# A change to a kernel

A Trainium2 kernel in raw Bass. Each change is traced through the code before it is run; then its result is given, and at the end why.

## The inputs

The reference program's inputs, by name, type and shape:

~~~text
L0_attn_x: float32 [8, 512, 128]
L0_attn_w_qkv: float32 [128, 3072]
L0_attn_w_out: float32 [1024, 128]
L0_attn_b_out: float32 [128]
L0_attn_ln_gamma: float32 [128]
L0_attn_ln_beta: float32 [128]
L0_ffn_gate_w: float32 [8, 128]
L0_ffn_w_up: float32 [8, 256, 128]
L0_ffn_w_down: float32 [8, 128, 256]
L0_ffn_expert_bias: float32 [8]
L1_attn_W_qkv: float32 [128, 3072]
L1_attn_b_qkv: float32 [3072]
L1_attn_W_out: float32 [1024, 128]
L1_attn_b_out: float32 [128]
L1_ffn_router_w: float32 [8, 128]
L1_ffn_wg: float32 [8, 128, 512]
L1_ffn_wu: float32 [8, 128, 512]
L1_ffn_wd: float32 [8, 512, 128]
~~~

## The kernel

This version passes the check below. Parts that the changes do not touch are left out, as marked.

~~~python
import numpy as np
import concourse.bass as bass
from concourse import mybir
from contextlib import ExitStack
P = 128
DIM = 128
BATCHES = 8
SEQ = 512
TILES_B = SEQ // P
TILES = BATCHES * TILES_B
INNER = 1024
GROUPS = INNER // P
N_GROUPS = BATCHES * GROUPS
EXPERTS = 8
TOP_K = 2
# ... lines 16 to 18 left out
CAP = int(1.25 * BATCHES * SEQ / EXPERTS)
SLOTS = EXPERTS * CAP
SLOT_TILES = CAP // P
SLOT_ROWS = SLOTS // P
# ... lines 23 to 26 left out
TOP_BIT = 29
OUTSIDE = P
HEADS = (4, 2)
WIDTH = (32, 64)
# ... lines 31 to 40 stand in the diff
C_IDENT = 0
C_BEFORE = C_IDENT + P
C_LOWER = C_BEFORE + P
C_SLOT0 = C_LOWER + EXPERTS * EXPERTS
# ... lines 45 to 58 left out
def program_order():
    order, streams = [], []
    def stream(part, at, calls, steps, start, end):
        streams.append((part, at, calls, steps, start, end))
    def flush():
        events = []
        for i, (part, at, calls, steps, start, end) in enumerate(streams):
# ... lines 66 to 69 left out
        events.sort(key=lambda e: e[:2])
        order.extend((part, *at) for _, _, part, at in events)
        streams.clear()
    def experts0(s, at, routed):
        stream("load0", (s,), 2, 2, at - 1, at + 0.9)
# ... lines 75 to 83 stand in the diff
        def queue(part, numbers, calls, steps, n):
            start, end = WHEN[l][part]
            stream(part, numbers, calls, steps, at + n + start, at + n + end)
        for n in range(N_GROUPS):
            b, g = divmod(n, GROUPS)
            queue("last", (l, n), 2, 2, n)
            queue("project", (l, n), 3, 3, n)
            queue("maxima", (l, n), heads * TILES_B, heads * TILES_B, n)
            queue("rows", (l, n), 1, 1, n)
            queue("probs", (l, n), (heads + 1) * TILES_B - 1, (heads + 1) * TILES_B, n)
# ... lines 94 to 106 stand in the diff
    experts0(1, at + N_GROUPS + OUT_OF_ATTENTION, True)
    flush()
    order.append(("experts1", 0))
    stream("fold", (), 1, 1, -GROUPS, -GROUPS)
    attention(1, 0)
# ... lines 112 to 117 stand in the diff
    def __init__(self, places):
        self.places = list(places)
        self.busy = set()
        self.at, self.nth, self.number, self.former, self.current = {}, {}, {}, {}, {}
    def take(self, key):
        place = next(p for p in self.places if p not in self.busy)
        self.places.remove(place)
        self.places.append(place)
        self.busy.add(place)
        self.at[key] = place
        self.number[key] = len(self.number)
        self.former[key] = self.current.get(place)
        self.nth[key] = self.nth[self.former[key]] + 1 if self.former[key] else 0
        self.current[place] = key
    def give(self, key):
        self.busy.remove(self.at[key])
class Engine:
    def __init__(self, queue):
        self.queue = queue
        self.seen = {}
    def wait_ge(self, semaphore, value):
        if self.seen.get(semaphore.name, 0) < value:
            self.queue.wait_ge(semaphore, value)
            self.seen[semaphore.name] = value
class Plan:
    def __init__(self, order):
        self.scores, self.probs = Ring((0, 1, 5)), Ring((2, 3))
        self.mixed, self.other = Ring((4,)), Ring((6, 7))
# ... lines 146 to 152 stand in the diff
        self.nth = {k: n for r in rings for k, n in r.nth.items()}
# ... lines 154 to 160 stand in the diff
        ring.take(key)
        ring.give(key)
    def normalise(self, key):
        self.moments.take(key)
        yield
        self.moments.give(key)
        self.xn.take(key)
        yield
# ... lines 169 to 184 stand in the diff
    def compute0(self, s, b):
        def up(e):
            for c in range(2):
                self.once(self.scores, ("up", s, b, e, c))
        up(0)
        yield
        for e in range(EXPERTS):
# ... lines 192 to 194 left out
            self.once(self.probs, ("down", s, b, e))
            yield
    def project(self, l, n):
        for w in "qkv":
            self.once(self.other, (w, l, n))
            if w == "v" and n % GROUPS == GROUPS - 1:
                self.xt.give(("a", l, n // GROUPS))
            yield
    def maxima(self, l, n):
        for i in range(HEADS[l] * TILES_B):
            self.once(self.scores, ("score", l, n, i))
            yield
    def rows(self, l, n):
        self.once(self.other, ("top", l, n))
# ... lines 209 to 218 left out
    def last(self, l, n):
        yield
        self.mixed.give(("o", l, n))
        yield
    def mix(self, l, n):
        dn, turned, back = ("dn", l, n), ("turned", l, n), ("back", l, n)
        self.other.take(dn)
        yield
        if l == 0:
            self.other.give(dn)
            yield
            self.other.take(turned)
            yield
            self.other.give(turned)
            yield
            self.other.take(back)
            yield
            self.other.give(back)
            yield
        else:
            for _ in range(TILES_B):
                yield
            self.other.give(dn)
            yield
    def out(self, l, b):
        self.other.take(("out", l, b))
        for _ in range(8):
# ... lines 246 to 256 stand in the diff
        yield
    def experts1(self, s):
        self.once(self.other, ("weights", s))
        for bit in range(TOP_BIT, -1, -1):
            self.once(self.other, ("reach", s, bit))
        self.once(self.other, ("threshold", s))
        self.once(self.probs, ("inside", s))
        self.once(self.probs, ("totals", s))
        self.once(self.other, ("tokens", s))
        def turn(e):
            for part in range(2):
                self.once(self.other, ("rows", s, e, part))
        turn(0)
        for e in range(EXPERTS):
            for f in range(HID1 // P):
                for half in range(2):
                    self.once(self.scores, ("gate", s, e, f, half))
                    self.once(self.probs, ("wide", s, e, f, half))
            if e + 1 < EXPERTS:
                turn(e + 1)
            self.once(self.mixed, ("narrow", s, e, 0))
            self.once(self.probs, ("narrow", s, e, 1))
        yield
def play(order, parts):
    under_way = {}
    for part, *numbers in order:
# ... lines 283 to 287 left out
def build(nc, x, w_qkv0, w_out0, b_out0, gamma0, beta0, gate0, up0, down0, bias0,
# ... lines 289 to 297 left out
    T_, S_, V_, G_, Y_ = nc.tensor, nc.scalar, nc.vector, nc.gpsimd, nc.sync
    order = program_order()
    plan = Plan(order)
    bank, nth, fills = plan.bank, plan.nth, plan.fills
    with ExitStack() as ctx:
        def sb(name, shape, dt=fp32):
            return ctx.enter_context(nc.sbuf_tensor(name, shape, dt))
        def sem(name):
            return ctx.enter_context(nc.semaphore(name))
        def sems(name, n):
            return [sem(f"{name}{i}") for i in range(n)]
        X = sb("X", [P, TILES, DIM])
        cst = sb("cst", [P, C_WIDTH])
        ident = cst[:, C_IDENT:C_BEFORE]
        before = cst[:, C_BEFORE:C_LOWER]
# ... lines 313 to 323 left out
        rows = sb("rows", [P, 4, DIM])
# ... lines 325 to 343 left out
        N_VALUES = 4
# ... lines 345 to 421 left out
        psum = ctx.enter_context(nc.psum_tensor("psum", [P, 8, 512], fp32))
        tokens = nc.dram_tensor("tokens", (TILES * P, DIM), fp32, kind="Internal").ap()
        slots_out = nc.dram_tensor("slots_out", (SLOTS, DIM), fp32, kind="Internal").ap()
# ... lines 425 to 430 left out
        weighed = sem("weighed")
        step_done = sem("step_done")
        constants_set = sem("constants_set")
        var_ready = sem("var_ready")
        x_low, up_low = sem("x_low"), sem("up_low")
        ones_set = sem("ones_set")
        weights_low = sem("weights_low")
        collected = sem("collected")
        searching = sem("searching")
        hot = sem("hot")
        routed = sem("routed")
        hot_used = sem("hot_used")
        high = sem("high")
        x_high, up_high = sem("x_high"), sem("up_high")
        squared = sem("squared")
        max_high = sem("max_high")
        spread = sem("spread")
        logits_exp = sem("logits_exp")
        rows_high = sem("rows_high")
        weights_high = sem("weights_high")
        normed = sem("normed")
# ... lines 452 to 459 stand in the diff
        got_up, got_down, got_qkv = sem("got_up"), sem("got_down"), sem("got_qkv")
        stacked = sems("stacked", N_STACK)
        max_rows = sems("max_rows", N_STACK)
        tokens_stored = sems("tokens_stored", 2)
# ... lines 464 to 466 left out
        stored = sem("stored")
        N_SMALL = 9
        def written(key):
            return filled[bank[key]], fills[key]
        def read(key):
            return released[bank[key]], nth[key] + 1
        def free(key):
            return (released[bank[key]], nth[key]) if nth[key] else None
# ... lines 475 to 487 left out
        for key, slot in plan.xn.at.items():
# ... lines 489 to 533 left out
        def _(queue):
            pe = Engine(queue)
            def place(key):
                if free(key):
                    pe.wait_ge(*free(key))
                return psum[:, bank[key], :], filled[bank[key]]
            def three_products(out_ap, weights, moving):
                for i, (w, m) in enumerate(((0, 0), (0, 1), (1, 0))):
                    ins = T_.matmul(out_ap, weights[w], moving[m], start=i == 0, stop=i == 2)
                return ins
            def turn(out_ap, tiles):
                for t, tile in enumerate(tiles):
                    ins = T_.matmul(out_ap[:, t * P:(t + 1) * P], tile, ident, is_transpose=True)
                return ins
# ... lines 548 to 553 left out
            def logits(key, weights):
                i = plan.xt.at[key]
                pe.wait_ge(*read(("norm", key)))
                pe.wait_ge(got_small, 16 * N_SMALL)
                bk, done = place(("logit", key))
                for t in range(TILES_B):
                    ins = T_.matmul(bk[:, t * EXPERTS:(t + 1) * EXPERTS], xT[i][:, t * P:(t + 1) * P], weights,
                                    start=True, stop=True)
                ins.then_inc(done, 1)
            def prepare0(s, b):
# ... lines 564 to 575 stand in the diff
                yield
                yield
                turn_rows_of(("a", l, b))
                yield
            def compute0(s, b):
                halves_x = stack[X_STACK[s]][:, b % 2, 0:2, :]
                def up(e):
                    for c in range(2):
                        col = (e * 2 + c) * P
                        pe.wait_ge(up_low, s * UP0 // SEQ + col // SEQ + 1)
                        pe.wait_ge(x_low, s * BATCHES + b + 1)
# ... lines 587 to 589 left out
                def down(e):
                    h = hid0[s][(b * EXPERTS + e) % 3]
                    pe.wait_ge(squared, ((s * BATCHES + b) * EXPERTS + e) * 2 + 2)
# ... lines 593 to 595 left out
                    for t in range(TILES_B):
                        for c in range(2):
                            ins = T_.matmul(bk[:, t * P:(t + 1) * P], h[:, c, t * P:(t + 1) * P], w[:, c, :],
                                            start=c == 0, stop=c == 1)
                    ins.then_inc(done, 1)
# ... lines 601 to 608 left out
            def project(l, n):
# ... lines 610 to 612 left out
                pe.wait_ge(*read(("norm", ("a", l, b))))
# ... lines 614 to 619 left out
                for t in range(TILES_B):
                    ins = T_.matmul(bk[:, t * P:(t + 1) * P], columns[:, t * P:(t + 1) * P],
                                    wqkv[:, 2 * INNER + g * P:2 * INNER + (g + 1) * P], start=True, stop=True)
                ins.then_inc(done, 1)
                yield
            def product(l, bk, st, side, h, cols, with_max):
                for r, (_, plain, full, slot) in enumerate(PARTS[l]):
                    k = full if with_max else plain
                    ins = T_.matmul(bk, st[0:k, side, slot + h, cols], st[0:k, 1 - side, slot + h, :],
# ... lines 629 to 639 left out
            def rows_of_maxima(l, n):
                n_top = HEADS[l] * TILES_B
                pe.wait_ge(*read(("score", l, n, n_top - 1)))
# ... lines 643 to 645 left out
            def weigh(l, n, kt):
                width = WIDTH[l]
                pe.wait_ge(*read(("prob", l, n, kt, HEADS[l] - 1)))
                pe.wait_ge(*read(("v", l, n)))
                if kt == 0 and free(("o", l, n)):
                    pe.wait_ge(*free(("o", l, n)))
                bk = psum[:, bank["o", l, n], :]
                for h in range(HEADS[l]):
                    c = slice(width * h, width * (h + 1))
                    ins = T_.matmul(bk[c, :], values[n % N_VALUES][:, kt, c],
                                    prob[l][(n * TILES_B + kt) % N_PROB][:, h, :],
                                    start=kt == 0, stop=kt == TILES_B - 1, tile_position=(0, width * h))
                ins.then_inc(weighed, 1)
# ... lines 659 to 675 left out
            def mix(l, n):
# ... lines 677 to 680 left out
                for h in range(HEADS[l]):
                    ins = T_.matmul(bk[width * h:width * (h + 1), :], ones[:, 0:width], total[l][i][:, h, :],
                                    start=True, stop=True, tile_position=(0, width * h))
                ins.then_inc(done, 1)
# ... lines 685 to 689 left out
                pe.wait_ge(*read(("dn", l, n)))
# ... lines 691 to 698 left out
            def project_out(l, b):
# ... lines 700 to 702 left out
                for t in range(TILES_B):
                    for g in range(GROUPS):
                        ins = T_.matmul(bk[:, t * P:(t + 1) * P], mixed[l][:, g, t * P:(t + 1) * P], wout[:, g, :],
                                        start=g == 0, stop=g == GROUPS - 1)
                        if g == GROUPS - 1 and t == TILES_B - 1:
                            ins.then_inc(done, 1)
                        if g % 4 == 3:
                            yield
            def fold():
# ... lines 712 to 714 left out
                for g in range(GROUPS):
                    ins = T_.matmul(bk[:, 0:DIM], bv[:, g:g + 1].to_broadcast([P, P]), wout[:, g, :],
                                    start=g == 0, stop=g == GROUPS - 1)
                ins.then_inc(done, 1)
                yield
            def search(s):
                pe.wait_ge(routed, (s + 1) * BATCHES)
# ... lines 722 to 732 left out
            def positions(s):
# ... lines 734 to 741 left out
                for j in range(n_all):
                    if j % step == 0:
                        pe.wait_ge(hot, (s * n_all + j) // step + 1)
                    ins = T_.matmul(bk[:, 0:2 * SLOT_ROWS], within_hot[j // step % 2][:, j % step, :],
                                    row_hot[:, j, :, :].rearrange("p x r -> p (x r)"), start=j == 0, stop=j == n_all - 1)
                    if j == n_all - 1:
                        ins.then_inc(done, 1)
                    elif j % step == step - 1:
                        ins.then_inc(hot_used, 1)
# ... lines 751 to 756 left out
            def experts1(s):
# ... lines 758 to 760 left out
                for e in range(EXPERTS):
# ... lines 762 to 764 left out
                    pe.wait_ge(*read(("rows", s, e, 1)))
# ... lines 766 to 777 left out
                    pe.wait_ge(*read(("wide", s, e, HID1 // P - 1, 1)))
                    pe.wait_ge(*experts_in(down_in, s, e, 16))
                    for part, (lo, hi) in enumerate(((0, 4), (4, SLOT_TILES))):
                        bk, done = place(("narrow", s, e, part))
                        for t in range(lo, hi):
                            for f in range(HID1 // P):
                                ins = T_.matmul(bk[:, (t - lo) * P:(t - lo + 1) * P], h[:, f, t * P:(t + 1) * P],
                                                wd[:, i, f, :], start=f == 0, stop=f == HID1 // P - 1)
                        ins.then_inc(done, 1)
                yield
            play(order, dict(prepare0=prepare0, route=route, ahead=ahead, compute0=compute0, project=project,
                             maxima=maxima, rows=rows_of_maxima, probs=probabilities, last=last_tile, mix=mix,
                             out=project_out, fold=fold, experts1=experts1))
        @block.scalar
        def _(queue):
            act = Engine(queue)
            def fill_xt(key):
                i = plan.xt.at[key]
                if plan.xt.former[key]:
                    for event in xt_free(plan.xt.former[key]):
                        act.wait_ge(*event)
                act.wait_ge(*written(("norm", key)))
                S_.activation(xT[i][:, :], psum[:, bank["norm", key], :], ACT.Copy).then_inc(
                    released[bank["norm", key]], 1)
            def standardise(key, to, sources, semaphore):
                i = plan.moments.at[key]
                act.wait_ge(rstd_ready, plan.moments.number[key] + 1)
                for t in range(TILES_B):
                    ins = S_.activation(to[:, t, :], sources[t], ACT.Identity, bias=shift[i][:, t:t + 1],
                                        scale=rstd[i][:, t:t + 1])
                ins.then_inc(semaphore, 1)
            def normalise(key, b):
                yield
                old = plan.xn.former[key]
                if old:
                    act.wait_ge(*written(("norm", old)))
                    if old in stores:
# ... lines 815 to 825 stand in the diff
                if s:
                    act.wait_ge(*last_product(UP_STACK[s]))
                for c in range(0, UP0, SEQ):
                    cols = slice(c, c + SEQ)
                    S_.activation(up_halves[s][:, 0, cols], weights0[s][0][:, cols], ACT.Copy).then_inc(up_high, 1)
                yield
            def prepare0(s, b):
                g, key = b % 2, ("f", s, b)
                yield from normalise(key, b)
                fill_xt(key)
                act.wait_ge(*read(("norm", key)))
                if b >= 2:
                    act.wait_ge(*written(("up", s, b - 2, EXPERTS - 1, 1)))
# ... lines 839 to 844 stand in the diff
                elif s:
                    act.wait_ge(*read(("down", 0, BATCHES - 2 + b, EXPERTS - 1)))
                bk = bank["logit", key]
                S_.activation(gate_score[g][:, :, :], psum[:, bk, 0:TILES_B * EXPERTS].rearrange(
                    "p (t e) -> p t e", t=TILES_B), ACT.Sigmoid).then_inc(released[bk], 1)
                yield
# ... lines 851 to 856 stand in the diff
            def ahead(l, b):
                yield from normalise(("a", l, b), b)
                fill_xt(("a", l, b))
                yield
            def compute0(s, b):
                def up(e):
                    n = (s * BATCHES + b) * EXPERTS + e
                    h = hid0[s][(b * EXPERTS + e) % 3]
                    for c in range(2):
                        key = ("up", s, b, e, c)
                        part = h[:, c, :]
                        if c == 0:
# ... lines 869 to 875 left out
                            S_.activation(part, psum[:, bank[key], :], ACT.Relu).then_inc(released[bank[key]], 1)
                        act.wait_ge(*read(key))
# ... lines 878 to 885 left out
            def project(l, n):
                b, g = divmod(n, GROUPS)
                hv = halves[n % 2]
                for which, (w, hi) in enumerate((("q", QH), ("k", KH))):
# ... lines 890 to 892 left out
                    elif l:
                        act.wait_ge(*read(("narrow", 0, EXPERTS - 1, 1)))
                    act.wait_ge(*written(key))
                    if l:
                        act.wait_ge(got_small, 16 * N_SMALL)
                        bias = bqk[:, which * GROUPS + g:which * GROUPS + g + 1]
                        S_.activation(hv[:, hi, :], psum[:, bank[key], :], ACT.Identity, bias=bias).then_inc(high, 1)
                    else:
                        S_.activation(hv[:, hi, :], psum[:, bank[key], :], ACT.Copy).then_inc(high, 1)
# ... lines 902 to 911 left out
            def rows_of_maxima(l, n):
# ... lines 913 to 918 left out
                S_.activation(mh[i][0:n_top, :], psum[0:n_top, bank[key], 0:P], ACT.Copy, scale=-1.0).then_inc(max_high, 1)
# ... lines 920 to 938 left out
            def last_tile(l, n):
# ... lines 940 to 946 left out
                S_.activation(weighted[l][n % 2], psum[:, bk, :], ACT.Copy).then_inc(released[bk], 1)
                yield
            def mix(l, n):
# ... lines 950 to 957 left out
                S_.activation(r, psum[:, bank[key], :], ACT.Copy).then_inc(released[bank[key]], 1)
# ... lines 959 to 961 left out
                act.wait_ge(*read(("turned", l, n)))
# ... lines 963 to 966 left out
            def experts1(s):
# ... lines 968 to 990 left out
                for e in range(EXPERTS):
                    i = e % 2
                    for f in range(HID1 // P):
                        for half in range(2):
                            at = (e * HID1 // P + f) * 2 + half
                            key = ("gate", s, e, f, half)
                            if at >= 3:
                                old = divmod(at - 3, 2 * HID1 // P)
                                act.wait_ge(*read(("wide", s, old[0], *divmod(old[1], 2))))
# ... lines 1000 to 1002 left out
                            S_.activation(gated[at % 3], psum[:, bank[key], 0:HALF_CAP], ACT.Silu).then_inc(
# ... lines 1004 to 1010 left out
                    for part, (lo, hi) in enumerate(((0, 4), (4, SLOT_TILES))):
                        key = ("narrow", s, e, part)
                        act.wait_ge(*written(key))
                        S_.activation(rows_out[i][:, lo:hi, :], psum[:, bank[key], 0:(hi - lo) * P].rearrange(
                            "p (t d) -> p t d", d=DIM), ACT.Copy).then_inc(released[bank[key]], 1)
# ... lines 1016 to 1022 stand in the diff
            counts = {}
            def tick(ins, semaphore=step_done):
                ins.then_inc(semaphore, 1)
                counts[semaphore.name] = counts.get(semaphore.name, 0) + 1
                return semaphore, counts[semaphore.name]
            def give(ins, key):
                ins.then_inc(released[bank[key]], 1)
                return read(key)
            x_done = [(got_x[b], 16) for b in range(BATCHES)]
            latest = {}
            def moments(key, sources):
                i = plan.moments.at[key]
                if plan.moments.former[key]:
                    dve.wait_ge(*standardised(plan.moments.former[key]))
                st = [tick(V_.bn_stats(stats[i][:, t, :], sources[t])) for t in range(TILES_B)]
                for t in range(TILES_B):
                    dve.wait_ge(*st[t])
                    ins = V_.bn_aggr(mv[i][:, t, :], stats[i][:, t, :])
                    tick(ins, var_ready if t == TILES_B - 1 else step_done)
            def normalise(key, b):
                dve.wait_ge(*x_done[b])
                moments(key, [X[:, b * TILES_B + t, :] for t in range(TILES_B)])
                yield
                yield
            def ranks(value, rank):
                wide = [P, TILES_B, EXPERTS, EXPERTS]
                vj = value.unsqueeze(2).to_broadcast(wide)
                ve = value.unsqueeze(3).to_broadcast(wide)
                if "ranks" in latest:
                    dve.wait_ge(*latest["ranks"])
# ... lines 1053 to 1056 left out
                c = tick(V_.tensor_tensor(equal[:, :, :, :], equal[:, :, :, :], lower.to_broadcast(wide), ALU.mult))
                dve.wait_ge(*a)
                dve.wait_ge(*c)
                c = tick(V_.tensor_tensor(beats[:, :, :, :], beats[:, :, :, :], equal[:, :, :, :], ALU.add))
                dve.wait_ge(*c)
                latest["ranks"] = tick(V_.tensor_reduce(rank, beats[:, :, :, :], AX.X, ALU.add))
                return latest["ranks"]
            def load0(s):
                yield
                for j, c in enumerate(range(0, UP0, SEQ)):
# ... lines 1067 to 1072 left out
            def prepare0(s, b):
                g, key = b % 2, ("f", s, b)
                yield from normalise(key, b)
                hx = stack[X_STACK[s]]
# ... lines 1077 to 1091 stand in the diff
                dve.wait_ge(*v)
                weight_done[s, b] = tick(V_.scalar_tensor_tensor(out=weight, in0=value, scalar=0.5, in1=value,
                                                                 op0=ALU.mult, op1=ALU.mult))
                yield
            def compute0(s, b):
                weight = gate_weight[b % 2]
                def up(e):
# ... lines 1099 to 1107 left out
                    give(V_.tensor_scalar(hid0[s][at % 3][:, 1, :], psum[:, bank[key], :], 0.0, None, ALU.max), key)
                def down(e):
# ... lines 1110 to 1112 left out
                    dve.wait_ge(*x_done[b])
                    for t in range(TILES_B):
                        tile = b * TILES_B + t
                        ins = V_.scalar_tensor_tensor(
                            out=X[:, tile, :], in0=psum[:, bank[key], t * P:(t + 1) * P], scalar=weight[:, t, e:e + 1],
                            in1=X[:, tile, :], op0=ALU.mult, op1=ALU.add)
                        x_done[b] = give(ins, key) if t == TILES_B - 1 else tick(ins)
# ... lines 1120 to 1162 left out
            def rows_of_maxima(l, n):
# ... lines 1164 to 1171 left out
            def mix(l, n):
# ... lines 1173 to 1175 left out
                if l == 0:
# ... lines 1177 to 1182 left out
                    give(V_.reciprocal(recips[i][:, :, :], psum[:, bank[turned], :].rearrange(
# ... lines 1184 to 1186 left out
                else:
                    dve.wait_ge(*written(key))
                    for q in range(TILES_B):
                        c = slice(q * P, (q + 1) * P)
                        done = tick(V_.reciprocal(psum[:, bank[key], c], psum[:, bank[key], c]))
# ... lines 1192 to 1196 left out
                dve.wait_ge(*read(("o", l, n)))
                if l == 0:
                    back = ("back", l, n)
                    dve.wait_ge(*written(back))
                    give(V_.tensor_tensor(mixed[l][:, g, :], weighted[l][i], psum[:, bank[back], :], ALU.mult), back)
                else:
# ... lines 1203 to 1230 stand in the diff
                dve.wait_ge(got_small, 16 * N_SMALL)
                dve.wait_ge(*written(key))
                give(V_.tensor_tensor(rows[:, 3, :], psum[:, bank[key], 0:DIM], rows[:, 3, :], ALU.add), key)
                yield
            def route(s, b):
                key, here = ("r", s, b), slice(b * TILES_B, (b + 1) * TILES_B)
# ... lines 1237 to 1242 stand in the diff
                if "route" in latest:
                    dve.wait_ge(*latest["route"])
                a = tick(V_.tensor_reduce(r_top[:, :], view, AX.X, ALU.max))
# ... lines 1246 to 1251 stand in the diff
                dve.wait_ge(*a)
                a = tick(V_.reciprocal(r_inv[:, :], r_sum[:, :]))
                dve.wait_ge(*a)
                a = tick(V_.tensor_tensor(score, score, r_inv[:, :].unsqueeze(2).to_broadcast(wide), ALU.mult))
                dve.wait_ge(*a)
                if s == 0:
                    dve.wait_ge(*read(("out", 0, BATCHES - 1)))
                a = ranks(score, R[:, here, :])
                dve.wait_ge(*a)
                a = tick(V_.scalar_tensor_tensor(out=value, in0=R[:, here, :], scalar=float(TOP_K), in1=score,
                                                 op0=ALU.is_lt, op1=ALU.mult))
                dve.wait_ge(*a)
                a = tick(V_.tensor_reduce(r_sel[:, :], value, AX.X, ALU.add))
                dve.wait_ge(*a)
                a = tick(V_.tensor_scalar(r_sel[:, :], r_sel[:, :], TOPW_EPS, None, ALU.add))
# ... lines 1267 to 1269 left out
                latest["route"] = tick(V_.tensor_tensor(W[:, here, :], value, r_inv[:, :].unsqueeze(2).to_broadcast(wide),
                                                        ALU.mult), routed)
                yield
            def collect(s, b):
                for t in range(b * TILES_B, (b + 1) * TILES_B):
                    for k in range(TOP_K):
                        at = t * TOP_K + k
                        dve.wait_ge(gathered[at % N_GOT], 16 * ((s * TILES * TOP_K + at) // N_GOT + 1))
                        dve.wait_ge(*x_done[b])
                        x_done[b] = tick(V_.scalar_tensor_tensor(out=X[:, t, :], in0=got[at % N_GOT],
                                                                 scalar=w_k[:, k, t:t + 1], in1=X[:, t, :],
                                                                 op0=ALU.mult, op1=ALU.add), collected)
                        yield
# ... lines 1283 to 1419 left out
            def experts1(s):
# ... lines 1421 to 1428 left out
                def split_weights(e):
                    i = e % 2
                    for j, w in enumerate((wg, wu)):
# ... lines 1432 to 1438 left out
                for e in range(EXPERTS):
                    if e >= 2:
                        dve.wait_ge(*written(("narrow", s, e - 2, 1)))
                    for f in range(HID1 // P):
                        for half in range(2):
                            at = (e * HID1 // P + f) * 2 + half
                            key = ("wide", s, e, f, half)
                            dve.wait_ge(*read(("gate", s, e, f, half)))
                            dve.wait_ge(*written(key))
                            give(V_.tensor_tensor(hid1[e % 2][:, f, half * HALF_CAP:(half + 1) * HALF_CAP],
                                                  psum[:, bank[key], 0:HALF_CAP], gated[at % 3], ALU.mult), key)
                            if f == 0 and half == 0 and e + 1 < EXPERTS:
                                split_weights(e + 1)
                    if e + 1 < EXPERTS:
                        turn_gathered(e + 1)
                yield
# ... lines 1455 to 1461 stand in the diff
            pool = Engine(queue)
            def invert_deviation(key):
                i, at = plan.moments.at[key], plan.moments.number[key]
                pool.wait_ge(var_ready, at + 1)
                pool.wait_ge(constants_set, 2)
                G_.tensor_scalar(rstd[i][:, :], mv[i][:, :, 1], eps_of(key), None, ALU.add).then_inc(inverted, 1)
                pool.wait_ge(inverted, 3 * at + 1)
                G_.tensor_tensor(rstd[i][:, :], rstd[i][:, :], minus_half[:, :], ALU.pow).then_inc(inverted, 1)
                pool.wait_ge(inverted, 3 * at + 2)
                G_.tensor_tensor(shift[i][:, :], mv[i][:, :, 0], rstd[i][:, :], ALU.mult).then_inc(inverted, 1)
                pool.wait_ge(inverted, 3 * at + 3)
                G_.tensor_scalar(shift[i][:, :], shift[i][:, :], -1.0, None, ALU.mult).then_inc(rstd_ready, 1)
# ... lines 1474 to 1478 left out
            def probabilities(l, n):
                heads = HEADS[l]
                to = total[l][n % 2]
                for kt in range(TILES_B):
# ... lines 1483 to 1485 left out
                    if kt:
                        old = prob[l][(tile - 1) % N_PROB] if kt == 1 else to
                        pool.wait_ge(*read(("prob", l, n, kt, heads - 1)))
# ... lines 1489 to 1492 left out
                        else:
                            pool.wait_ge(*arena_free(l))
                        for h in range(heads):
# ... lines 1496 to 1519 stand in the diff
                    for k in range(TOP_K):
                        at = s * TILES * TOP_K + t * TOP_K + k
                        if at >= N_GOT:
                            pool.wait_ge(collected, at - N_GOT + 1)
                        G_.indirect_dma_start(
                            got[at % N_GOT], None, slots_out,
                            bass.IndirectOffsetOnAxis(ap=idx_in[:, k, t:t + 1].bitcast(u32), axis=0),
                            bounds_check=SLOTS - 1, oob_is_err=False).then_inc(gathered[at % N_GOT], 16)
                        yield
            def experts1(s):
                def gather_rows(e):
                    i = e % 2
                    pool.wait_ge(*read(("tokens", s)))
                    for event in all_tokens_sent(s):
                        pool.wait_ge(*event)
                    if e >= 2:
                        pool.wait_ge(*written(("rows", s, e - 2, 1)))
                    for t in range(SLOT_TILES):
                        r = e * SLOT_TILES + t
                        G_.indirect_dma_start(
                            rows_in[i][:, t, :], None, tokens,
                            bass.IndirectOffsetOnAxis(ap=token_of[:, r:r + 1].bitcast(u32), axis=0),
                            bounds_check=TILES * P - 1, oob_is_err=False).then_inc(rows_ready[i], 16)
                for e in range(EXPERTS):
# ... lines 1544 to 1550 stand in the diff
            def load(to, of, semaphore):
                Y_.dma_start(to, of).then_inc(semaphore, 16)
            def load0(s):
                if s:
                    sp.wait_ge(*last_value(0, BATCHES - 1))
# ... lines 1556 to 1563 left out
            def load_attention(l):
                if l:
                    sp.wait_ge(*written(("narrow", 0, EXPERTS - 1, 1)))
                    sp.wait_ge(*written(("out", 0, BATCHES - 1)))
# ... lines 1568 to 1570 left out
            def project(l, n):
# ... lines 1572 to 1576 left out
                for w in "qk":
                    sp.wait_ge(*read((w, l, n)))
# ... lines 1579 to 1585 left out
            def rows_of_maxima(l, n):
                s, i, st = n % N_STACK, n % 2, stack[n % N_STACK]
                at, slot = PARTS[l][-1][1], PARTS[l][-1][3]
                sp.wait_ge(*read(("top", l, n)))
# ... lines 1590 to 1594 left out
            def route(s, b):
# ... lines 1596 to 1604 left out
            def experts1(s):
# ... lines 1606 to 1611 left out
                if s:
                    sp.wait_ge(*last_value(1, BATCHES - 1))
                else:
                    sp.wait_ge(*written(("down", 1, BATCHES - 1, EXPERTS - 1)))
# ... lines 1616 to 1618 left out
                for e in range(EXPERTS):
# ... lines 1620 to 1625 left out
                    if s and e < 2:
                        sp.wait_ge(collected, TILES * TOP_K)
                    sp.wait_ge(*read(("narrow", s, e, 0)))
                    sp.wait_ge(*read(("narrow", s, e, 1)))
# ... lines 1630 to 1644 left out
            play(order, dict(load0=load0, load_attention=load_attention, project=project, rows=rows_of_maxima,
                             route=route, experts1=experts1))
            for b in range(BATCHES):
                sp.wait_ge(collected, TILES * TOP_K + (b + 1) * TILES_B * TOP_K)
                Y_.dma_start(out_v[b], X[:, b * TILES_B:(b + 1) * TILES_B, :]).then_inc(stored, 16)
            sp.wait_ge(stored, 16 * BATCHES)
# ... lines 1651 to 1691 left out
~~~

## The check

Each version is built for the chip and then run in the instruction-level simulator with its race detector on. The run must end, and the outputs must be finite and agree with the reference within bounds. A version can fail by a data race, a semaphore race, a deadlock, NaN or inf, wrong values, a read of memory that it has not written, or a refusal by the build. The simulator fills memory that was never written with NaN and refuses most reads of bytes that still belong to an earlier tile.

## Change 1, to the kernel above

~~~diff
--- before.py
+++ after.py
@@ -31,10 +31,10 @@
 WHEN = (
     dict(project=(-0.11, 0.67), maxima=(0.97, 1.82), rows=(1.85, 1.85), probs=(2.21, 3.17),
          last=(3.18, 3.24), mix=(3.51, 4.19), out=(4.24, 5.01), ahead=(-2.20, -0.56),
-         finish=(5.05, 6.50)),
+         finish=(4.85, 4.85), settle=(5.19, 5.40)),
     dict(project=(0.12, 0.60), maxima=(1.02, 1.56), rows=(1.78, 1.78), probs=(2.21, 3.17),
          last=(3.03, 3.30), mix=(3.53, 4.18), out=(4.15, 4.75), ahead=(-2.50, -0.89),
-         finish=(4.65, 4.65), collect=(-5.00, -3.00), route=(5.10, 6.50)))
+         gather=(-5.50, -4.00), collect=(-4.00, -2.60), route=(4.90, 6.70)))
 EXPERT_ROUNDS = 1.6
 INTO_ATTENTION = 1.2
 OUT_OF_ATTENTION = 2.7
@@ -75,9 +75,9 @@
         for b in range(BATCHES):
             here = at + b * EXPERT_ROUNDS
             stream("compute0", (s, b), 16, 16, here, here + EXPERT_ROUNDS)
-            stream("prepare0", (s, b), 5, 5, here - EXPERT_ROUNDS, here - 0.05)
+            stream("prepare0", (s, b), 6, 6, here - EXPERT_ROUNDS, here - 0.05)
             if routed:
-                stream("route", (0, b), 4, 3, here + EXPERT_ROUNDS, here + 2 * EXPERT_ROUNDS)
+                stream("route", (0, b), 6, 5, here + EXPERT_ROUNDS, here + 2 * EXPERT_ROUNDS)
     def attention(l, at):
         heads = HEADS[l]
         stream("load_attention", (l,), 1, 1, at - GROUPS, at - GROUPS)
@@ -94,13 +94,16 @@
             queue("mix", (l, n), 6, 6, n)
             if g == GROUPS - 1:
                 queue("out", (l, b), 9, 12, n)
-                queue("finish", (l, b), 1 if l else 3, 3, n)
+                if l == 0:
+                    queue("finish", (b,), 1, 1, n)
+                    queue("settle", (b,), 2, 2, n)
             if g == 0:
                 queue("ahead", (l, b), 3, 3, n)
                 if l == 1:
+                    queue("gather", (0, b), TILES_B * TOP_K, TILES_B * TOP_K, n)
                     queue("collect", (0, b), TILES_B * TOP_K, TILES_B * TOP_K, n)
             if g == GROUPS - 1 and l == 1:
-                queue("route", (1, b), 4, 4, n)
+                queue("route", (1, b), 6, 6, n)
     at = EXPERT_ROUNDS * BATCHES - INTO_ATTENTION
     experts0(0, 0, False)
     attention(0, at)
@@ -112,6 +115,7 @@
     flush()
     order.append(("experts1", 1))
     for b in range(BATCHES):
+        order.extend([("gather", 1, b)] * (TILES_B * TOP_K))
         order.extend([("collect", 1, b)] * (TILES_B * TOP_K))
     return order
 class Ring:
@@ -146,7 +150,7 @@
         self.moments, self.xn, self.xt = Ring(range(3)), Ring(range(2)), Ring(range(3))
         parts = dict(prepare0=self.prepare0, compute0=self.compute0, route=self.route,
                      project=self.project, maxima=self.maxima, rows=self.rows, probs=self.probabilities,
-                     last=self.last, mix=self.mix, out=self.out, finish=self.finish, ahead=self.ahead, fold=self.fold, experts1=self.experts1)
+                     last=self.last, mix=self.mix, out=self.out, finish=self.finish, settle=self.settle, ahead=self.ahead, fold=self.fold, experts1=self.experts1)
         play(order, parts)
         rings = (self.scores, self.probs, self.mixed, self.other)
         self.bank = {k: p for r in rings for k, p in r.at.items()}
@@ -154,7 +158,7 @@
         self.fills, count = {}, dict.fromkeys(range(8), 0)
         for r in rings:
             for k in r.at:
-                if k[0] != "o":
+                if k[0] not in ("o", "settle"):
                     count[self.bank[k]] += 1
                     self.fills[k] = count[self.bank[k]]
     def once(self, ring, key):
@@ -169,16 +173,19 @@
         self.once(self.other, ("norm", key))
         self.xn.give(key)
         self.xt.take(key)
+    def scored(self, key):
+        yield from self.normalise(key)
+        yield
+        self.other.take(("logit", key))
+        self.xt.give(key)
+        yield
+        self.other.give(("logit", key))
+        yield
+        yield
     def prepare0(self, s, b):
-        yield from self.normalise(("f", s, b))
-        self.once(self.other, ("logit", ("f", s, b)))
-        self.xt.give(("f", s, b))
-        yield
+        return self.scored(("f", s, b))
     def route(self, s, b):
-        yield from self.normalise(("r", s, b))
-        self.once(self.other, ("logit", ("r", s, b)))
-        self.xt.give(("r", s, b))
-        yield
+        return self.scored(("r", s, b))
     def ahead(self, l, b):
         yield from self.normalise(("a", l, b))
         yield
@@ -246,11 +253,14 @@
             yield
         self.other.give(("out", l, b))
         yield
-    def finish(self, l, b):
-        if l == 0:
-            self.moments.take(("y", b))
-            yield
-            self.moments.give(("y", b))
+    def finish(self, b):
+        self.moments.take(("y", b))
+        yield
+    def settle(self, b):
+        self.moments.give(("y", b))
+        self.other.take(("settle", b))
+        yield
+        self.other.give(("settle", b))
         yield
     def fold(self):
         self.once(self.other, ("fold",))
@@ -452,8 +462,6 @@
         y_normed = sem("y_normed")
         inverted = sem("inverted")
         rstd_ready = sem("rstd_ready")
-        finishing = sem("finishing")
-        residual = sem("residual")
         summed = sem("summed")
         got_consts, got_small = sem("got_consts"), sem("got_small")
         got_x = sems("got_x", BATCHES)
@@ -564,12 +572,14 @@
                 yield
                 yield
                 turn_rows_of(("f", s, b))
+                yield
                 logits(("f", s, b), gate_w[:, :])
                 yield
             def route(s, b):
                 yield
                 yield
                 turn_rows_of(("r", s, b))
+                yield
                 logits(("r", s, b), router_w[:, :])
                 yield
             def ahead(l, b):
@@ -815,11 +825,13 @@
                         act.wait_ge(*tokens_sent(old))
                 standardise(key, xn[plan.xn.at[key]], [X[:, b * TILES_B + t, :] for t in range(TILES_B)], normed)
                 yield
-            def finish(l, b):
-                yield
-                if l == 0:
-                    standardise(("y", b), y, [y[:, t, :] for t in range(TILES_B)], y_normed)
-                    yield
+            def settle(b):
+                key = ("settle", b)
+                act.wait_ge(*free(key))
+                standardise(("y", b), psum[:, bank[key], :].rearrange("p (t d) -> p t d", t=TILES_B),
+                            [y[:, t, :] for t in range(TILES_B)], y_normed)
+                yield
+                yield
             def load0(s):
                 yield
                 act.wait_ge(got_up, 16 * (s + 1))
@@ -839,6 +851,8 @@
                 elif s:
                     act.wait_ge(*last_product(X_STACK[s]))
                 S_.activation(stack[X_STACK[s]][:, g, 0, :], xT[plan.xt.at[key]][:, :], ACT.Copy).then_inc(x_high, 1)
+                yield
+                yield
                 act.wait_ge(*written(("logit", key)))
                 if b >= 2:
                     act.wait_ge(*read(("down", s, b - 2, EXPERTS - 1)))
@@ -851,6 +865,8 @@
             def route(s, b):
                 yield from normalise(("r", s, b), b)
                 fill_xt(("r", s, b))
+                yield
+                yield
                 act.wait_ge(*read(("logit", ("r", s, b))))
                 S_.activation(r_score[:, :, :], r_value[:, :, :], ACT.Exp).then_inc(logits_exp, 1)
                 yield
@@ -1016,7 +1032,7 @@
                 yield
             play(order, dict(load0=load0, prepare0=prepare0, route=route, ahead=ahead, compute0=compute0,
                              project=project, rows=rows_of_maxima, probs=probabilities, last=last_tile, mix=mix,
-                             finish=finish, experts1=experts1))
+                             settle=settle, experts1=experts1))
         @block.vector
         def _(queue):
             dve = Engine(queue)
@@ -1077,15 +1093,16 @@
                 dve.wait_ge(x_high, s * BATCHES + b + 1)
                 tick(V_.tensor_tensor(hx[:, g, 1, :], xT[plan.xt.at[key]][:, :], hx[:, g, 0, :].bitcast(fp32),
                                       ALU.subtract), x_low)
+                yield
+                yield
+                yield
                 score, value, rank, weight = (t[g][:, :, :] for t in (gate_score, gate_value, gate_rank, gate_weight))
                 bias = gate_b[:, :].unsqueeze(1).to_broadcast([P, TILES_B, EXPERTS])
                 dve.wait_ge(*read(("logit", key)))
                 dve.wait_ge(got_small, 16 * N_SMALL)
                 v = tick(V_.tensor_tensor(value, score, bias, ALU.add))
-                yield
                 dve.wait_ge(*v)
                 r = ranks(value, rank)
-                yield
                 dve.wait_ge(*r)
                 v = tick(V_.scalar_tensor_tensor(out=value, in0=rank, scalar=float(TOP_K), in1=score,
                                                  op0=ALU.is_lt, op1=ALU.mult))
@@ -1203,28 +1220,42 @@
                     dve.wait_ge(*done)
                     give(V_.tensor_tensor(mixed[l][:, g, :], weighted[l][i], psum[:, bank[key], :], ALU.mult), key)
                 yield
+            def row(r):
+                return rows[:, r, :].unsqueeze(1).to_broadcast([P, TILES_B, DIM])
             def project_out(l, b):
-                key = ("out", l, b)
+                key, xb = ("out", l, b), X[:, b * TILES_B:(b + 1) * TILES_B, :]
                 rows_b = psum[:, bank[key], :].rearrange("p (t d) -> p t d", t=TILES_B)
                 for _ in range(8):
                     yield
-                if l or b:
-                    dve.wait_ge(residual, l * BATCHES + b)
                 dve.wait_ge(got_small, 16 * N_SMALL)
                 if l:
                     dve.wait_ge(*read(("fold",)))
-                dve.wait_ge(*written(key))
-                ins = V_.tensor_tensor(y[:, :, :], rows_b, rows[:, 3 if l else 0, :].unsqueeze(1).to_broadcast(
-                    [P, TILES_B, DIM]), ALU.add)
-                latest["y"] = give(ins, key)
-                x_done[b] = residual, l * BATCHES + b + 1
-                yield
-            def finish(l, b):
-                if l == 0:
-                    dve.wait_ge(*latest["y"])
-                    moments(("y", b), [y[:, t, :] for t in range(TILES_B)])
-                    yield
-                    yield
+                    dve.wait_ge(*written(key))
+                    a = tick(V_.tensor_tensor(rows_b, rows_b, row(3), ALU.add))
+                    dve.wait_ge(*a)
+                    dve.wait_ge(*x_done[b])
+                    x_done[b] = give(V_.tensor_tensor(xb, xb, rows_b, ALU.add), key)
+                else:
+                    if b:
+                        dve.wait_ge(y_normed, b)
+                    dve.wait_ge(*written(key))
+                    latest["y"] = give(V_.tensor_tensor(y[:, :, :], rows_b, row(0), ALU.add), key)
+                yield
+            def finish(b):
+                dve.wait_ge(*latest["y"])
+                moments(("y", b), [y[:, t, :] for t in range(TILES_B)])
+                yield
+            def settle(b):
+                key, xb = ("settle", b), X[:, b * TILES_B:(b + 1) * TILES_B, :]
+                rows_b = psum[:, bank[key], :].rearrange("p (t d) -> p t d", t=TILES_B)
+                yield
+                dve.wait_ge(y_normed, b + 1)
+                a = tick(V_.tensor_tensor(rows_b, rows_b, row(1), ALU.mult))
+                dve.wait_ge(*a)
+                a = tick(V_.tensor_tensor(rows_b, rows_b, row(2), ALU.add))
+                dve.wait_ge(*a)
+                dve.wait_ge(*x_done[b])
+                x_done[b] = give(V_.tensor_tensor(xb, xb, rows_b, ALU.add), key)
                 yield
             def fold():
                 key = ("fold",)
@@ -1237,6 +1268,8 @@
                 wide = [P, TILES_B, EXPERTS]
                 score, value = r_score[:, :, :], r_value[:, :, :]
                 yield from normalise(key, b)
+                yield
+                yield
                 bk = bank["logit", key]
                 view = psum[:, bk, 0:TILES_B * EXPERTS].rearrange("p (t e) -> p t e", t=TILES_B)
                 dve.wait_ge(*written(("logit", key)))
@@ -1246,6 +1279,7 @@
                 dve.wait_ge(*a)
                 give(V_.tensor_tensor(value, view, r_top[:, :].unsqueeze(2).to_broadcast(wide), ALU.subtract),
                      ("logit", key))
+                yield
                 yield
                 dve.wait_ge(logits_exp, s * BATCHES + b + 1)
                 a = tick(V_.tensor_reduce(r_sum[:, :], score, AX.X, ALU.add))
@@ -1455,7 +1489,7 @@
             tick(V_.memset(ones[:, :], 1.0), constants_set)
             tick(V_.memset(minus_half[:, :], -0.5), constants_set)
             play(order, dict(load0=load0, prepare0=prepare0, compute0=compute0, project=project, maxima=maxima,
-                             rows=rows_of_maxima, mix=mix, out=project_out, finish=finish, route=route, collect=collect,
+                             rows=rows_of_maxima, mix=mix, out=project_out, finish=finish, settle=settle, route=route, collect=collect,
                              ahead=lambda l, b: normalise(("a", l, b), b), fold=fold, experts1=experts1))
         @block.gpsimd
         def _(queue):
@@ -1496,24 +1530,10 @@
                             ins = G_.tensor_tensor(to[:, h, :], old[:, h, :], prob[l][tile % N_PROB][:, h, :], ALU.add)
                         ins.then_inc(summed, 1)
                         yield
-            def finish(l, b):
-                xb = X[:, b * TILES_B:(b + 1) * TILES_B, :]
-                if l:
-                    pool.wait_ge(*read(("out", l, b)))
-                    G_.tensor_tensor(xb, xb, y[:, :, :], ALU.add).then_inc(residual, 1)
-                    yield
-                    return
+            def finish(b):
                 invert_deviation(("y", b))
                 yield
-                yield
-                pool.wait_ge(y_normed, b + 1)
-                for j, (r, op) in enumerate(((1, ALU.mult), (2, ALU.add))):
-                    G_.tensor_tensor(y[:, :, :], y[:, :, :], rows[:, r, :].unsqueeze(1).to_broadcast(
-                        [P, TILES_B, DIM]), op).then_inc(finishing, 1)
-                    pool.wait_ge(finishing, 2 * b + j + 1)
-                G_.tensor_tensor(xb, xb, y[:, :, :], ALU.add).then_inc(residual, 1)
-                yield
-            def collect(s, b):
+            def gather(s, b):
                 for i in range(2):
                     pool.wait_ge(*experts_in(slots_stored, s, EXPERTS - 2 + i, 16))
                 for t in range(b * TILES_B, (b + 1) * TILES_B):
@@ -1544,7 +1564,7 @@
                     gather_rows(e)
                 yield
             play(order, dict(prepare0=of_batch("f"), route=of_batch("r"), ahead=of_batch("a"), probs=probabilities,
-                             finish=finish, collect=collect, experts1=experts1))
+                             finish=finish, gather=gather, experts1=experts1))
         @block.sync
         def _(queue):
             sp = Engine(queue)
~~~

### Trace

1. The diff, hunk by hunk.
- WHEN: new times for `finish`, `settle`, `gather`, `collect`, `route`.
- Streams: `prepare0` 5 to 6 calls; `route` 4 to 6 calls for both s; `finish` splits into `finish` (1 call) and `settle` (2 calls), l=0 only; `gather` (8 calls) is split from `collect`, also in the tail loop.
- Plan: a "settle" key in ring `other` (banks 6, 7), excluded from `fills`; `scored` holds "logit" over two calls; `moments` for ("y", b) is held from `finish` to `settle`.
- Semaphores `finishing` and `residual` go.
- PE: one more yield before `logits` in `prepare0` and `route`.
- ACT: `settle` writes PSUM from `y`; two yields are added in each of `prepare0` and `route`.
- DVE: `prepare0` yields are moved; `project_out`, `finish`, `settle` are rewritten and touch `y`, `X`, PSUM, `rows`; `route` gains two yields after `normalise` and one after the logit `give`.
- Pool: `finish` shrinks to `invert_deviation`; `collect` becomes `gather`.

2. Is the settle bank counted consistently? `written` uses `filled` and `fills`, which only PE increments, so skipping "settle" there is right. `released` uses `nth`, which counts the settle key, and DVE gives once through `give(..., key)`. The next PE user of that bank waits for `nth`, which includes that release. ACT first does `act.wait_ge(*free(key))`; banks 6 and 7 were used long before, so `free` is not None. Closed.

3. Operands of settle. ACT writes fp32 to PSUM, which is allowed. Each DVE instruction has one PSUM input: `rows_b` with `row(1)`, `rows_b` with `row(2)`, `xb` with `rows_b`. The Trainium skill's PSUM page says a second PSUM tensor input reads as zeros; no instruction here has two. Each in-place step waits for its predecessor through `a`. DVE reads only after `y_normed >= b+1`.

4. Is `y` overwritten too early? `project_out(0, b)` waits `y_normed >= b` for b > 0, so ACT has finished reading batch b-1. ACT waited on `rstd_ready`, which follows the DVE statistics of the same `y`. For b=0 there is no earlier user among these lines. `finish` uses `latest["y"]`: `out` starts at 4.24 with call 9 eight steps later, 4.24 + 0.77*8/12 = 4.75 if spacing is by `steps`, before 4.85. The spacing lines are left out.

5. Removed waits on `residual`. X now changes only on DVE for these parts. At l=0, `x_done[b]` becomes the settle release, and `prepare0(1, b)` waits on it in `normalise`. At l=1 it becomes the "out" release, issued at about 4.55, and `route(1, b)` begins at 4.90. ACT's earlier read of X in `ahead` precedes, in ACT order, the increment of `y_normed` that settle waits on. Closed.

6. Does ring `other`, with two places, overflow? With spacing (end-start)/steps at l=1: `dn` is held from .53 to 1.07; the route logit from call 4 at 5.8 to call 5 at 6.1, thus .80 to 1.10 modulo one. `rows` needs a place at .78, `project` at 1.12; both miss the doubly held span. At l=0, settle holds 5.19 to 5.295, after `back` ends near 4.08 of the following group. No third holder appears under that spacing; the exact spacing line is left out.

7. Gather before collect: gathers of batch b run at -5.5 to about -4.2, collects from -4.0. Pool waits `collected >= at - N_GOT + 1`. With N_GOT of at least 8 this waits only on the previous batch. With fewer, Pool would wait on a later DVE event. N_GOT is left out, so this stays open.

8. Calls of `prepare0`, counted per engine. Plan: `normalise` yields twice, then call 3 norm, call 4 takes logit, call 5 gives it, call 6 ends at a yield: 6. PE: call 3 turns, call 4 logits. ACT: call 3 fills xT and `x_high`, call 5 sigmoid. DVE: call 3 `x_low`, then yields 3, 4, 5, and call 6 computes ranks and weight. Six calls reach every instruction.

9. Calls of `route`. Plan uses `scored`: 6. PE: call 3 turns, call 4 logits. ACT: `normalise` yields 1 and 2, call 3 `fill_xt`, yields 3 and 4, call 5 exp with `logits_exp`. On DVE:
- call 1: `moments`, first yield of `normalise`;
- call 2: second yield;
- call 3: first added yield;
- call 4: second added yield;
- call 5: reduce max, subtract, `give` of logit, then the added yield;
- call 6: resumes and stops at once at the old `yield`;
- call 7 would run `dve.wait_ge(logits_exp, ...)`, the sum, `ranks`, and the final `tensor_tensor(W[...], ...)` with `routed`.
Before the change the same count was 2 yields, logit in call 3, the rest in call 4, matching `4`.

10. Are there seven events? `stream("route", (0, b), 6, 5, ...)` and `queue("route", (1, b), 6, 6, n)` give six calls; the 5 in the first is the spacing count. Comparison with `out` (9 calls, 12 steps, eight yields then work in call 9 on DVE) shows the first number is the number of calls. `play` is partly left out, but it walks `order` once and advances a generator per event. Even if it drained generators at the end, the remainder would stand after `experts1` on DVE.

11. Consequence. `routed` is incremented only in the call 7 part. PE `search(s)` does `pe.wait_ge(routed, (s + 1) * BATCHES)`, for s=0 that is 8. After eight `route(0, b)` streams with six calls each the count is 0. PE stops in the first expert search, and DVE and ACT then wait on PE fills in `experts1`.

12. Could a race be met sooner, with the `latest["route"]` wait gone? `r_value` of batch b+1 is written after `written(logit, b+1)`. PE's logits follow ACT's `fill_xt` for b+1, which follows ACT's exp of b on the in-order ACT queue, and that exp waited for DVE's `give`. So the r_top and r_value reuse stays ordered. `r_score` has only ACT as user now.

13. Weighing. The riskiest new data access, ACT writing bank 6 or 7 in settle, is closed by `free(key)` and by the `y_normed` wait. The N_GOT question is open, and it would also be a hang. The certain fault on every schedule is the missing seventh call of DVE `route`: `routed` stays at 0 against a wait for 8. The forecast is a deadlock at the first expert search.

Verdict before the run: it deadlocks (chance of passing: 5 in 100).

### Result

The version deadlocked.

~~~text
DeadlockException: Deadlock detected!
simulate(): machine quiescent with 21 timeline(s) still parked — deadlock:
  core 0 I-10063: parked on SemWait { wait: SyncWait { sync_type: semaphore, id: 127, ant_name: Some("routed"), wait_mode: sem_ge_imm, wait_value: Some(8), wait_reg: None }, receive_overhead_ns: 29 }
  core 0 I-21699: parked on SemWait { wait: SyncWait { sync_type: semaphore, id: 107, ant_name: Some("filled7"), wait_mode: sem_ge_imm, wait_value: Some(271), wait_reg: None }, receive_overhead_ns: 8 }
[cut]
~~~

## Trying a fix

Steps 9 to 11 found this fault: the message's `routed` with wait_value 8 is the wait of PE `search(0)`, and the only increment sits in a seventh call of DVE `route`. The second parked wait, `filled7` at 271, is unattributed in the cut message. One yield must go.

~~~diff
--- before.py
+++ after.py
@@ -1281,5 +1281,4 @@
                      ("logit", key))
                 yield
-                yield
                 dve.wait_ge(logits_exp, s * BATCHES + b + 1)
                 a = tick(V_.tensor_reduce(r_sum[:, :], score, AX.X, ALU.add))
~~~

With one yield gone, DVE `route` still gives the logit in call 5, as the plan and the ACT exp do, and call 6 runs the sum, `ranks` and the `routed` increment. Eight batches then bring the count to 8. The six planned calls stay. The main risk is a fault hidden behind the first search, above all `N_GOT` below 8 in `gather`, which the printed lines cannot settle; the other new waits trace cleanly. Chance of passing: 85 in 100.

The patched version passed the check.

The run confirms that the count of calls was the fault and that no second fault stops this check; on a chip the patched version was not run. The patch cures it: the eight `route(0, b)` parts, on which `search(0)` waits, now reach the `routed` increment. It gives up only the spare pause between the logit `give` and the sum; all other hunks stay, though none was tested alone. Dropping a leading yield is another place.

## Why change 1 failed

The rule comes from the code: a part emits only what its allotted calls reach, and the number given to `stream` or `queue` holds for every engine's generator. Before the change DVE `route` did its logit work in call 3 and the rest in call 4, the last of four. A chip would hang too (not run), since no other printed line raises `routed`.

The trace in hindsight. The forecast was right. Steps 9 to 11 decided it, and they hold. Step 10 rested on the left-out lines of `play`; the deadlock and the pass after one yield was removed bear its reading out. Step 12 calls the `latest["route"]` wait gone, and it calls ACT the only user of `r_score`; both hold here, since `latest["route"]` is set and DVE reads `score` only in the seventh call. Step 13 overstates a side point: a small `N_GOT` would make Pool wait on a later DVE event, which is a hang only if DVE needs later Pool work to reach that event. Steps 4 and 6 rested on the left-out spacing. Step 7 left `N_GOT` open; the patched version keeps the same `gather` and `collect` lines and ran to the end, so no hang arises there in the simulator.

To carry over. When yields are added to or moved within a part whose call count is fixed in a shared order, or when that count is changed, count the calls on every engine up to the last instruction and its semaphore increment, and compare with the count given to `stream` or `queue`.
